# A change to a kernel

A Trainium2 kernel in Tile for eight cores. Each change is traced through the code before it is run; then its result is given, and at the end why.

## The inputs

From the reference program:

~~~python
kernel_name = 'mk_vit_tower_d1_tok_img1024_r4_658b71'
~~~

The reference program's inputs, by name, type and shape, before any split over the cores:

~~~text
x: bfloat16 [32, 3, 64, 64]
L0_tok_W: bfloat16 [256, 768]
L0_tok_b: bfloat16 [256]
L0_attn_w_q: bfloat16 [256, 1024]
L0_attn_w_k: bfloat16 [256, 1024]
L0_attn_w_v: bfloat16 [256, 1024]
L0_attn_w_u: bfloat16 [1024, 256]
L0_attn_b_u: bfloat16 [256]
L0_ffn_router_weight: bfloat16 [32, 256]
L0_ffn_e_score_bias: bfloat16 [32]
L0_ffn_gate_up_proj: bfloat16 [32, 256, 256]
L0_ffn_down_proj: bfloat16 [32, 256, 128]
L0_ffn_shared_gate_w: bfloat16 [256, 256]
L0_ffn_shared_up_w: bfloat16 [256, 256]
L0_ffn_shared_down_w: bfloat16 [256, 256]
~~~

## The kernel

This version passes the check below.

~~~python
import concourse.bass as bass
from concourse import mybir
BF = mybir.dt.bfloat16
FH = mybir.dt.float16
F32 = mybir.dt.float32
I32 = mybir.dt.int32
ALU = mybir.AluOpType
ACT = mybir.ActivationFunctionType
AX = mybir.AxisListType
ENG = mybir.EngineType
GROUPS = [list(range(8))]
LN64 = 4.1588830833596715
def input_shard_spec():
    c = ("core_a", "core_b", "hbm")
    return {
        "x": (c, None, None, None),
        "L0_ffn_gate_up_proj": (c, None, None),
        "L0_ffn_down_proj": (c, None, None),
    }
def kernel(tc, ins, outs):
    nc = tc.nc
    out = outs[0]
    vcopy, scopy = nc.vector.tensor_copy, nc.scalar.copy
    with (
        tc.sbuf_pool(name="sb", bufs=1) as sb,
        tc.psum_pool(name="ps", bufs=6) as psp,
        tc.psum_pool(name="fp", bufs=1) as fpp,
        tc.psum_pool(name="wp", bufs=1) as wpp,
        tc.manual_schedule(engines={ENG.PE, ENG.Activation, ENG.DVE, ENG.SP, ENG.Pool}),
    ):
        def tile(shape, dt, name):
            return sb.tile(shape, dt, name=name)
        def ps(shape, dt=F32):
            return psp.tile(shape, dt, name="mm", tag="mm")
        def tp(shape, dt=BF):
            return psp.tile(shape, dt, name="tps", tag="mm")
        nc.scalar.preload_act_table_set("natural_log_exp_and_others")
        w_sb = tile([128, 2, 768], BF, "w_sb")
        wsrc = ins["L0_tok_W"][:, :].rearrange("(j p) f -> p j f", p=128)
        nc.sync.dma_start(out=w_sb[:, 0], in_=wsrc[:, 0])
        x_sb = tile([48, 4, 256], BF, "x_sb")
        nc.sync.dma_start(out=x_sb[:], in_=ins["x"][:, :, :, :].rearrange("b c (n r) w -> (c n) b (r w)", r=4))
        nc.sync.dma_start(out=w_sb[:, 1], in_=wsrc[:, 1])
        b_sb = tile([1, 256], BF, "b_sb")
        nc.sync.dma_start(out=b_sb[:], in_=ins["L0_tok_b"][:].unsqueeze(0))
        bu_sb = tile([1, 256], BF, "bu_sb")
        nc.scalar.dma_start(out=bu_sb[:], in_=ins["L0_attn_b_u"][:].unsqueeze(0))
        wqkv = {n: tile([128, 2, 1024], BF, "w" + n) for n in ("q", "k", "v")}
        wu = tile([128, 8, 256], BF, "wu")
        def load_w(n):
            nc.sync.dma_start(out=wqkv[n][:], in_=ins["L0_attn_w_" + n][:, :].rearrange("(j p) f -> p j f", p=128))
        load_w("q")
        load_w("k")
        nc.sync.dma_start(out=wu[:], in_=ins["L0_attn_w_u"][:, :].rearrange("(j p) f -> p j f", p=128))
        load_w("v")
        gu = tile([128, 8, 256], BF, "gu")
        nc.sync.dma_start(out=gu[:], in_=ins["L0_ffn_gate_up_proj"][:, :, :].rearrange("e (j p) h -> p (e j) h", p=128))
        r_sb = tile([32, 256], BF, "r_sb")
        nc.sync.dma_start(out=r_sb[:], in_=ins["L0_ffn_router_weight"][:, :])
        sh = {}
        for n in ("gate", "up", "down"):
            t = tile([128, 2, 256], BF, "sh_" + n)
            nc.sync.dma_start(out=t[:], in_=ins[f"L0_ffn_shared_{n}_w"][:, :].rearrange("(j p) f -> p j f", p=128))
            sh[n] = t
        dn = tile([128, 8, 128], BF, "dn")
        nc.sync.dma_start(out=dn[:], in_=ins["L0_ffn_down_proj"][:, :, :].rearrange("e (j p) i -> p (e j) i", p=128))
        eb_sb = tile([64, 32], BF, "eb_sb")
        nc.sync.dma_start(out=eb_sb[:], in_=ins["L0_ffn_e_score_bias"][:].partition_broadcast(64))
        zt = tile([128, 256], BF, "zt")
        nc.vector.memset(zt[:], 0.0)
        wps = wpp.tile([128, 256], F32, name="wps")
        def warm(n):
            for _ in range(n):
                nc.tensor.matmul(wps[:, 0:128], lhsT=zt[:, 0:128], rhs=zt[:, 0:128], start=True, stop=True)
        warm(21)
        ident = tile([128, 128], BF, "ident")
        nc.gpsimd.memset(ident[:], 1.0)
        nc.gpsimd.affine_select(out=ident[:], in_=ident[:], compare_op=ALU.is_equal, fill=0.0, base=0,
                                pattern=[[-1, 128]], channel_multiplier=1)
        qi = tile([128, 16], I32, "qi")
        ki = tile([128, 16], I32, "ki")
        nc.gpsimd.iota(qi[:], pattern=[[0, 16]], base=0, channel_multiplier=1)
        nc.gpsimd.iota(ki[:], pattern=[[1, 16]], base=0, channel_multiplier=0)
        own = tile([128, 4, 64], BF, "own")
        nc.gpsimd.memset(own[:], 1.0)
        nc.gpsimd.affine_select(out=own[:], in_=own[:], compare_op=ALU.is_ge, fill=0.0, base=0,
                                pattern=[[128, 4], [-8, 64]], channel_multiplier=1)
        nc.gpsimd.affine_select(out=own[:], in_=own[:], compare_op=ALU.is_ge, fill=0.0, base=7,
                                pattern=[[-128, 4], [8, 64]], channel_multiplier=-1)
        pblk = tile([128, 8, 64], FH, "pblk")
        nc.gpsimd.memset(pblk[:], 0.0)
        onesh = tile([128, 128], FH, "onesh")
        nc.vector.memset(onesh[:], 1.0 / 256.0)
        onesb = tile([128, 128], BF, "onesb")
        nc.vector.memset(onesb[:], 1.0 / 256.0)
        eps = tile([128, 1], F32, "eps")
        nc.vector.memset(eps[:], 1e-5)
        ln64 = tile([128, 1], F32, "ln64")
        nc.vector.memset(ln64[:], -LN64)
        ones1 = tile([1, 64], BF, "ones1")
        nc.vector.memset(ones1[:], 1.0)
        pid = nc.vector.partition_id()
        qblk = tile([128, 8, 4, 2, 16], FH, "qblk")
        nc.vector.memset(qblk[:], 0.0)
        identh = tile([128, 128], FH, "identh")
        vcopy(identh[:], ident[:])
        nc.vector.tensor_single_scalar(qi[:], qi[:], 15, op=ALU.bitwise_and)
        mask = tile([128, 16], BF, "mask")
        nc.vector.tensor_tensor(out=mask[:], in0=ki[:], in1=qi[:], op=ALU.is_gt)
        nc.vector.tensor_scalar_mul(mask[:], mask[:], -1.0e30)
        selc = tile([32, 4], BF, "selc")
        vcopy(selc[:], ident[0:32, bass.ds(pid * 4, 4)])
        sel = tile([32, 4, 128], BF, "sel")
        vcopy(sel[:], selc[:].unsqueeze(2).to_broadcast([32, 4, 128]))
        wT = tile([128, 6, 256], BF, "wT")
        def t_w(j, g, eng):
            t = tp([128, 3, 128])
            for i in range(3):
                c = g * 3 + i
                nc.tensor.transpose(t[:, i, :], w_sb[:, j, c * 128:(c + 1) * 128], ident[:])
            eng(wT[:, g * 3:g * 3 + 3, j * 128:(j + 1) * 128], t[:])
        t_w(0, 0, scopy)
        xp = tp([128, 4, 2, 48])
        for r in range(2):
            for b in range(4):
                nc.tensor.transpose(xp[:, b, r, :], x_sb[:, b, r * 128:r * 128 + 128], ident[0:48, 0:48])
        xT = tile([128, 6, 64], BF, "xT")
        for o in range(2):
            src = xp[o * 64:o * 64 + 64].rearrange("p b r (c n) -> p r c b n", c=3)
            for u in (o, 1 - o):
                dst = xT[u * 64:u * 64 + 64].rearrange("p (r k) (b n) -> p r k b n", r=2, b=4)
                for h in range(2):
                    if u == o:
                        vcopy(dst[:, h, o:o + 2], src[:, h, 0:3:2])
                    else:
                        vcopy(dst[:, h, 2 * o], src[:, h, 1])
        t_w(0, 1, scopy)
        t_w(1, 0, scopy)
        t_w(1, 1, vcopy)
        fin = fpp.tile([64, 256], F32, name="fin")
        def fin_patch(c0, c1):
            for c in range(c0, c1):
                nc.tensor.matmul(fin[:], lhsT=xT[:, c, :], rhs=wT[:, c, :], start=False, stop=False)
        hT = ps([128, 2, 64])
        for j in range(2):
            nc.tensor.matmul(hT[:, j, :], lhsT=b_sb[:, j * 128:(j + 1) * 128], rhs=ones1[:], start=True, stop=False)
            for c in range(6):
                nc.tensor.matmul(hT[:, j, :], lhsT=wT[:, c, j * 128:(j + 1) * 128], rhs=xT[:, c, :], start=False, stop=c == 5)
            if j == 1:
                warm(3)
        hT16 = tile([128, 2, 64], FH, "hT16")
        vcopy(hT16[:], hT[:])
        mn = ps([128, 64])
        for k in range(2):
            nc.tensor.matmul(mn[:], lhsT=onesh[:], rhs=hT16[:, k, :], start=k == 0, stop=k == 1)
        nc.tensor.matmul(fin[:], lhsT=ones1[:], rhs=b_sb[:], start=True, stop=False)
        fin_patch(0, 2)
        xc = tile([128, 2, 64], FH, "xc")
        nc.vector.tensor_tensor(out=xc[:], in0=hT16[:], in1=mn[:].unsqueeze(1).to_broadcast([128, 2, 64]), op=ALU.subtract)
        hT32 = tile([128, 2, 64], F32, "hT32")
        scopy(hT32[:], hT[:])
        bum = tile([1, 1], F32, "bum")
        buc = tile([1, 256], FH, "buc")
        nc.scalar.activation(out=buc[:], in_=bu_sb[:], func=ACT.Copy, scale=-1.0 / 256.0, accum_out=bum[:])
        nc.scalar.activation(out=buc[:], in_=bu_sb[:], func=ACT.Identity, bias=bum[:])
        sq = tile([128, 2, 64], BF, "sq")
        nc.vector.tensor_tensor(out=sq[:], in0=xc[:], in1=xc[:], op=ALU.mult)
        sqd = tile([128, 2, 4, 2, 16], BF, "sqd")
        xcb = xc[:].rearrange("p k (b q) -> p (k b) q", b=4).unsqueeze(2).to_broadcast([128, 8, 2, 16])
        nc.gpsimd.tensor_tensor(out=sqd[:].rearrange("p k b r q -> p (k b) r q"), in0=xcb, in1=xcb, op=ALU.mult)
        kT = tile([128, 8, 64], FH, "kT")
        qk = {}
        def proj(n, g):
            dst = ps([128, 4, 64])
            for p in range(4):
                a = g * 4 + p
                for k in range(2):
                    nc.tensor.matmul(dst[:, p, :], lhsT=wqkv[n][:, k, a * 128:(a + 1) * 128], rhs=xc[:, k, :], start=k == 0, stop=k == 1)
            qk[n, g] = dst
        def qevac(g, par, eng):
            sl = slice(par * 64, par * 64 + 64)
            eng(qblk[sl, g * 4:(g + 1) * 4, :, par, :], qk["q", g][sl].rearrange("p a (b q) -> p a b q", b=4))
        proj("q", 0)
        var = ps([128, 64])
        for k in range(2):
            nc.tensor.matmul(var[:], lhsT=onesb[:], rhs=sq[:, k, :], start=k == 0, stop=k == 1)
        proj("q", 1)
        qevac(0, 0, vcopy)
        qevac(0, 1, vcopy)
        rs1 = tile([128, 64], F32, "rs1")
        nc.scalar.activation(out=rs1[:], in_=var[:], func=ACT.Ln, bias=eps[:])
        nc.scalar.activation(out=rs1[:], in_=rs1[:], func=ACT.Exp, scale=-0.5)
        qevac(1, 0, scopy)
        qevac(1, 1, scopy)
        proj("k", 0)
        proj("k", 1)
        for g in range(2):
            nc.vector.tensor_tensor(out=kT[:, g * 4:(g + 1) * 4], in0=qk["k", g][:],
                                    in1=rs1[:].unsqueeze(1).to_broadcast([128, 4, 64]), op=ALU.mult)
        n1 = tile([128, 2, 64], FH, "n1")
        nc.vector.tensor_tensor(out=n1[:], in0=xc[:], in1=rs1[:].unsqueeze(1).to_broadcast([128, 2, 64]), op=ALU.mult)
        sp = ps([128, 8, 16])
        nc.tensor.matmul(sp[:], lhsT=ident[:], rhs=mask[:].unsqueeze(1).to_broadcast([128, 8, 16]), start=True, stop=False)
        vd = ps([128, 1])
        for k in range(2):
            nc.tensor.matmul(vd[:], lhsT=sqd[:, k].rearrange("p b r q -> p (b r q)"), rhs=onesb[:, 0:1], start=k == 0, stop=k == 1)
        fin_patch(2, 3)
        rq = tile([128, 1], F32, "rq")
        nc.scalar.activation(out=rq[:], in_=vd[:], func=ACT.Ln, bias=eps[:])
        nc.scalar.activation(out=rq[:], in_=rq[:], func=ACT.Exp, scale=-0.5, bias=ln64[:])
        for p in range(8):
            for b in range(4):
                nc.tensor.matmul(sp[32 * b:32 * b + 32, p, :], lhsT=qblk[:, p, b].rearrange("p r q -> p (r q)"),
                                 rhs=kT[:, p, b * 16:(b + 1) * 16], start=False, stop=p == 7)
        wmh = tile([128, 8], FH, "wmh")
        half, w = wu[:, 4:8], 256
        while w > 32:
            w //= 2
            nxt = tile([128, 4, w], F32, f"wsum{w}")
            nc.gpsimd.tensor_tensor(out=nxt[:], in0=half[:, :, 0:w], in1=half[:, :, w:2 * w], op=ALU.add)
            half = nxt
        wma = tile([128, 8], F32, "wma")
        wjunk = tile([128, 256], BF, "wjunk")
        def rowsum(p):
            nc.scalar.activation(out=wjunk[:], in_=wu[:, p, :], func=ACT.Copy, accum_out=wma[:, p:p + 1])
        v_sb = tile([64, 1024], FH, "v_sb")
        vps = []
        for hlf in range(2):
            vp = ps([64, 512])
            for k in range(2):
                nc.tensor.matmul(vp[:], lhsT=n1[:, k, :], rhs=wqkv["v"][:, k, hlf * 512:(hlf + 1) * 512], start=k == 0, stop=k == 1)
            vps.append(vp)
        fin_patch(3, 6)
        rowsum(0)
        guT = tile([128, 2, 8, 128], BF, "guT")
        dnT = tile([128, 8, 128], BF, "dnT")
        shT = {n: tile([128, 2, 256], BF, "shT_" + n) for n in ("gate", "up", "down")}
        rT = tile([128, 2, 32], BF, "rT")
        def t_router(eng):
            t = tp([128, 2, 32])
            for k in range(2):
                nc.tensor.transpose(t[:, k, :], r_sb[:, k * 128:(k + 1) * 128], ident[0:32, 0:32])
            eng(rT[:], t[:])
        def t_gu(k, hf, eng):
            t = tp([128, 4, 128])
            for i in range(4):
                nc.tensor.transpose(t[:, i, :], gu[:, hf * 4 + i, k * 128:(k + 1) * 128], ident[:])
            eng(guT[:, k, hf * 4:(hf + 1) * 4], t[:])
        def t_dn(hf, eng):
            t = tp([128, 4, 128])
            for i in range(4):
                nc.tensor.transpose(t[:, i, :], dn[:, hf * 4 + i, :], ident[:])
            eng(dnT[:, hf * 4:(hf + 1) * 4], t[:])
        def t_sh(n, eng):
            t = tp([128, 2, 256])
            for k in range(2):
                for j in range(2):
                    nc.tensor.transpose(t[:, k, j * 128:(j + 1) * 128], sh[n][:, j, k * 128:(k + 1) * 128], ident[:])
            eng(shT[n][:], t[:])
        mx = tile([128, 8], F32, "mx")
        nc.vector.tensor_reduce(out=mx[:], in_=sp[:], axis=AX.X, op=ALU.max)
        sc = tile([128, 8, 16], F32, "sc")
        nc.vector.tensor_tensor(out=sc[:], in0=sp[:], in1=mx[:].unsqueeze(2).to_broadcast([128, 8, 16]), op=ALU.subtract)
        nc.vector.tensor_reduce(out=wma[:, 2:3], in_=wu[:, 2, :], axis=AX.X, op=ALU.add)
        ex = tile([128, 8, 16], F32, "ex")
        nc.scalar.activation(out=ex[:], in_=sc[:], func=ACT.Exp, scale=rq[:])
        rowsum(1)
        for hlf in range(2):
            scopy(v_sb[:, hlf * 512:(hlf + 1) * 512], vps[hlf][:])
        warm(9)
        sm = tile([128, 8], F32, "sm")
        nc.vector.tensor_reduce(out=sm[:], in_=ex[:], axis=AX.X, op=ALU.add)
        nc.vector.reciprocal(sm[:], sm[:])
        for b in (3, 0, 1, 2):
            s = slice(32 * b, 32 * b + 32)
            eng = nc.gpsimd if b == 3 else nc.vector
            eng.tensor_tensor(out=pblk[s, :, b * 16:(b + 1) * 16], in0=ex[s],
                              in1=sm[s].unsqueeze(2).to_broadcast([32, 8, 16]), op=ALU.mult)
        pT = tile([64, 8, 128], FH, "pT")
        nc.vector.tensor_reduce(out=wma[:, 3:4], in_=wu[:, 3, :], axis=AX.X, op=ALU.add)
        nc.vector.tensor_reduce(out=wma[:, 4:8], in_=half[:], axis=AX.X, op=ALU.add)
        nc.vector.tensor_scalar_mul(wmh[:], wma[:], 1.0 / 256.0)
        for g, eng in ((0, vcopy), (1, scopy)):
            t = tp([64, 4, 128], FH)
            for p in range(4):
                nc.tensor.transpose(t[:, p, :], pblk[:, g * 4 + p, :], identh[:])
            eng(pT[:, g * 4:(g + 1) * 4], t[:])
        t_gu(0, 0, vcopy)
        xc32 = tile([128, 2, 64], F32, "xc32")
        nc.vector.tensor_tensor(out=xc32[:], in0=hT32[:], in1=mn[:].unsqueeze(1).to_broadcast([128, 2, 64]), op=ALU.subtract)
        aT = tile([128, 8, 64], FH, "aT")
        for g, eng in ((0, vcopy), (1, scopy)):
            pv = ps([128, 4, 4, 2, 16])
            for p in range(4):
                a = g * 4 + p
                nc.tensor.matmul(pv[:, p].rearrange("p b r q -> p (b r q)"), lhsT=v_sb[:, a * 128:(a + 1) * 128], rhs=pT[:, a, :], start=True, stop=True)
            for par in range(2):
                s = slice(par * 64, par * 64 + 64)
                eng(aT[s, g * 4:(g + 1) * 4, :].rearrange("p a (b q) -> p a b q", b=4), pv[s, :, :, par, :])
        t_gu(1, 0, scopy)
        t_router(vcopy)
        oT = ps([128, 2, 64])
        mo = ps([128, 64])
        def out_part(p0, p1):
            for p in range(p0, p1):
                nc.tensor.matmul(mo[:], lhsT=wmh[:, p:p + 1].to_broadcast([128, 128]), rhs=aT[:, p, :], start=p == 0, stop=p == 7)
            for p in range(p0, p1):
                for j in range(2):
                    nc.tensor.matmul(oT[:, j, :], lhsT=wu[:, p, j * 128:(j + 1) * 128], rhs=aT[:, p, :], start=False, stop=p == 7 and j == 1)
        for j in range(2):
            nc.tensor.matmul(oT[:, j, :], lhsT=buc[:, j * 128:(j + 1) * 128], rhs=ones1[:], start=j == 0, stop=False)
        out_part(0, 4)
        out_part(4, 8)
        t_gu(0, 1, scopy)
        xm = tile([128, 2, 64], F32, "xm")
        nc.vector.tensor_tensor(out=xm[:], in0=xc32[:], in1=mo[:].unsqueeze(1).to_broadcast([128, 2, 64]), op=ALU.subtract)
        h1c = tile([128, 2, 64], F32, "h1c")
        nc.vector.tensor_tensor(out=h1c[:], in0=oT[:], in1=xm[:], op=ALU.add)
        t_gu(1, 1, scopy)
        sq2 = tile([128, 2, 64], BF, "sq2")
        nc.vector.tensor_tensor(out=sq2[:], in0=h1c[:], in1=h1c[:], op=ALU.mult)
        nc.tensor.matmul(fin[:], lhsT=ones1[:], rhs=bu_sb[:], start=False, stop=False)
        def fin_attn(p0, p1):
            for p in range(p0, p1):
                nc.tensor.matmul(fin[:], lhsT=aT[:, p, :], rhs=wu[:, p, :], start=False, stop=False)
        fin_attn(0, 3)
        var2 = ps([128, 64])
        for k in range(2):
            nc.tensor.matmul(var2[:], lhsT=onesb[:], rhs=sq2[:, k, :], start=k == 0, stop=k == 1)
        rs2 = tile([128, 64], F32, "rs2")
        nc.scalar.activation(out=rs2[:], in_=var2[:], func=ACT.Ln, bias=eps[:])
        nc.scalar.activation(out=rs2[:], in_=rs2[:], func=ACT.Exp, scale=-0.5)
        t_sh("gate", vcopy)
        t_dn(0, scopy)
        n2 = tile([128, 2, 64], FH, "n2")
        for k in range(2):
            nc.vector.tensor_tensor(out=n2[:, k], in0=h1c[:, k], in1=rs2[:], op=ALU.mult)
        t_sh("up", vcopy)
        fin_attn(3, 5)
        every = [tile([128, 8, 64], FH, f"every{k}") for k in range(2)]
        comb_all = tile([32, 8, 64], BF, "comb_all")
        with tc.collective(replica_groups=GROUPS, shared_outs=[every[0][:], every[1][:]], sems=2) as cc:
            inc = [cc.remote_dma_broadcast_einops(every[k][:], n2[:, k], remote_sem=cc.sems[k], repeat="R p f -> S p R f") for k in range(2)]
            for k in range(2):
                cc.wait_inc(cc.sems[k], inc[k], acquire=[every[k][:]])
        lp = ps([64, 32])
        for k in range(2):
            nc.tensor.matmul(lp[:], lhsT=n2[:, k, :], rhs=rT[:, k, :], start=k == 0, stop=k == 1)
        nmx = tile([64, 1], F32, "nmx")
        nc.vector.tensor_reduce(out=nmx[:], in_=lp[:], axis=AX.X, op=ALU.max, negate=True)
        re = tile([64, 32], F32, "re")
        rsum = tile([64, 1], F32, "rsum")
        nc.scalar.activation(out=re[:], in_=lp[:], func=ACT.Exp, bias=nmx[:], accum_out=rsum[:])
        nc.scalar.preload_act_table_set("silu_and_others")
        t_dn(1, vcopy)
        fin_attn(5, 8)
        corr = tile([64, 32], F32, "corr")
        nc.vector.scalar_tensor_tensor(out=corr[:], in0=eb_sb[:], scalar=rsum[:], in1=re[:], op0=ALU.mult, op1=ALU.add)
        top = tile([64, 8], F32, "top")
        nc.vector.max(out=top[:], in_=corr[:])
        nc.vector.memset(top[:, 6:8], 3.0e38)
        repl = tile([64, 32], F32, "repl")
        nc.vector.match_replace(out=repl[:], in_to_replace=top[:], in_values=corr[:], imm_value=-3.0e38)
        num = tile([64, 32], F32, "num")
        ssum = tile([64, 1], F32, "ssum")
        nc.vector.scalar_tensor_tensor(out=num[:], in0=repl[:], scalar=-3.0e38, in1=re[:], op0=ALU.is_le, op1=ALU.mult, accum_out=ssum[:])
        den = tile([64, 1], F32, "den")
        nc.vector.tensor_scalar(out=den[:], in0=rsum[:], scalar1=1e-12, scalar2=ssum[:], op0=ALU.mult, op1=ALU.max)
        comb = tile([64, 32], BF, "comb")
        nc.vector.reciprocal(den[:], den[:])
        nc.vector.tensor_scalar_mul(comb[:], num[:], den[:])
        ev = [every[k][:].rearrange("p r t -> p t r") for k in range(2)]
        cv = comb_all[:].rearrange("e r t -> e t r")
        def gate_up_k(dst, e, j, k):
            nc.tensor.matmul(dst[:].rearrange("p (t r) -> p t r", r=8), lhsT=guT[:, k, 2 * e + j, :], rhs=ev[k], start=k == 0, stop=k == 1)
        def gate_up(e):
            res = []
            for j in range(2):
                dst = ps([128, 512])
                for k in range(2):
                    gate_up_k(dst, e, j, k)
                res.append(dst)
            return res
        def act_mul(e, gup):
            sg = tile([128, 512], BF, f"sg{e}")
            nc.scalar.activation(out=sg[:], in_=gup[0][:], func=ACT.Silu)
            t1 = tile([128, 512], BF, f"t1{e}")
            nc.vector.tensor_tensor(out=t1[:], in0=sg[:], in1=gup[1][:], op=ALU.mult)
            return t1
        def weight(e):
            wb = ps([128, 512])
            nc.tensor.matmul(wb[:].rearrange("p (t r) -> p t r", r=8), lhsT=sel[:, e, :], rhs=cv, start=True, stop=True)
            ws = tile([128, 512], BF, f"ws{e}")
            scopy(ws[:], wb[:])
            return ws
        def weigh(e, t1, ws):
            hm = tile([128, 512], BF, f"hm{e}")
            nc.vector.tensor_tensor(out=hm[:], in0=t1[:], in1=ws[:], op=ALU.mult)
            return hm
        def down(e, hm):
            for c in range(4):
                nc.tensor.matmul(d[c // 2][:, c % 2, :], lhsT=hm[:, c * 128:(c + 1) * 128],
                                 rhs=dnT[:, 2 * e:2 * e + 2, :].rearrange("p j h -> p (j h)"), start=e == 0 and c % 2 == 0, stop=e == 3 and c % 2 == 1)
        gup0 = [ps([128, 512]) for _ in range(2)]
        gup1 = [ps([128, 512]) for _ in range(2)]
        gate_up_k(gup0[0], 0, 0, 0)
        gate_up_k(gup0[1], 0, 1, 0)
        gate_up_k(gup0[0], 0, 0, 1)
        gate_up_k(gup0[1], 0, 1, 1)
        gate_up_k(gup1[0], 1, 0, 0)
        gate_up_k(gup1[0], 1, 0, 1)
        ct = tp([32, 64])
        nc.tensor.transpose(ct[:], comb[:], ident[0:64, 0:64])
        for k in range(2):
            gate_up_k(gup1[1], 1, 1, k)
        cT = tile([32, 64], BF, "cT")
        vcopy(cT[:], ct[:])
        with tc.collective(replica_groups=GROUPS, shared_outs=[comb_all[:]], sems=1) as cc:
            (r1,) = cc.sems
            i1 = cc.remote_dma_broadcast_einops(comb_all[:], cT[:], remote_sem=r1, repeat="R p f -> S p R f")
            cc.wait_inc(r1, i1, acquire=[comb_all[:]])
        t10 = act_mul(0, gup0)
        t11 = act_mul(1, gup1)
        sgu = ps([128, 4, 64])
        for h, w in ((0, shT["gate"]), (1, shT["up"])):
            for j in range(2):
                for k in range(2):
                    nc.tensor.matmul(sgu[:, 2 * h + j, :], lhsT=w[:, k, j * 128:(j + 1) * 128], rhs=n2[:, k, :], start=k == 0, stop=k == 1)
        t_sh("down", scopy)
        gup2 = gate_up(2)
        ssg = tile([128, 2, 64], F32, "ssg")
        nc.scalar.activation(out=ssg[:], in_=sgu[:, 0:2], func=ACT.Silu)
        shm = tile([128, 2, 64], BF, "shm")
        nc.vector.tensor_tensor(out=shm[:], in0=ssg[:], in1=sgu[:, 2:4], op=ALU.mult)
        t12 = act_mul(2, gup2)
        w0 = weight(0)
        hm0 = weigh(0, t10, w0)
        w1 = weight(1)
        hm1 = weigh(1, t11, w1)
        gup3 = gate_up(3)
        t13 = act_mul(3, gup3)
        w2 = weight(2)
        w3 = weight(3)
        hm2 = weigh(2, t12, w2)
        hm3 = weigh(3, t13, w3)
        d = [ps([128, 2, 256]) for _ in range(2)]
        down(0, hm0)
        down(1, hm1)
        for j in range(2):
            nc.tensor.matmul(fin[:], lhsT=shm[:, j, :], rhs=shT["down"][:, j, :], start=False, stop=j == 1)
        h2 = tile([64, 256], F32, "h2")
        scopy(h2[:], fin[:])
        down(2, hm2)
        down(3, hm3)
        part = [tile([128, 2, 256], BF, f"part{g}") for g in range(2)]
        recv = [tile([128, 2, 256], BF, f"recv{g}") for g in range(2)]
        scopy(part[0][:], d[0][:])
        vcopy(part[1][:], d[1][:])
        with tc.collective(replica_groups=GROUPS, shared_outs=[recv[0][:], recv[1][:]], sems=2) as cc:
            inc = [cc.remote_dma_broadcast_einops(recv[g][:], part[g][:], remote_sem=cc.sems[g], rearrange="R (t S) c h -> S (t R) c h") for g in range(2)]
            for g in range(2):
                cc.wait_inc(cc.sems[g], inc[g], acquire=[recv[g][:]])
        warm(10)
        mine = [tile([32, 256], BF, f"mine{g}") for g in range(2)]
        for g in range(2):
            rows = slice(32 * g, 32 * g + 32)
            fs = ps([64, 256])
            for c in (2 * g, 2 * g + 1):
                nc.tensor.matmul(fs[rows], lhsT=own[:, c, rows], rhs=recv[g][:, c % 2, :], start=c % 2 == 0, stop=c % 2 == 1)
            nc.vector.tensor_tensor(out=mine[g][:], in0=fs[rows], in1=h2[rows], op=ALU.add)
        fin_all = [tile([32, 8, 256], BF, f"fin_all{g}") for g in range(2)]
        with tc.collective(replica_groups=GROUPS, shared_outs=[fin_all[0][:], fin_all[1][:]], sems=2) as cc:
            inc = [cc.remote_dma_broadcast_einops(fin_all[g][:], mine[g][:], remote_sem=cc.sems[g], repeat="R p f -> S p R f") for g in range(2)]
            for g in range(2):
                cc.wait_inc(cc.sems[g], inc[g], acquire=[fin_all[g][:]])
        dst = out[:, :, :].rearrange("(r b) n h -> (b n) r h", r=8)
        for g, eng in ((0, nc.sync), (1, nc.scalar)):
            eng.dma_start(out=dst[32 * g:32 * g + 32], in_=fin_all[g][:])
~~~

## The check

Each version is built for the chip and then run in the instruction-level simulator with its race detector on. The run must end, and the outputs must be finite and agree with the reference within bounds. A version can fail by a data race, a semaphore race, a deadlock, NaN or inf, wrong values, a read of memory that it has not written, or a refusal by the build. The simulator fills memory that was never written with NaN and refuses most reads of bytes that still belong to an earlier tile. Tile gives a tile its slot at its first write; tiles of one tag take their slots in the order in which the code first writes them, while other ready work may be reordered; a deadlock over slots is found when the kernel is built. The race detector takes semaphore waits and drains, with what follows from them, as order. Queue order serves between TensorE's matmuls and transposes, except in the row-tile case below; on another engine it does not order a compute instruction's write after an earlier compute instruction's read, whatever the distance. It also counts as data races, when nothing orders them, two engines on one PSUM bank and 32-partition quadrant, reads included; two matmuls from different row tiles of one tiling mode into one bank and quadrant; and two Pool instructions in which different Q7 cores both read or both write the same 16 partitions, the cores being counted from each operand's start partition. A wait on an engine's compute instruction covers its earlier compute instructions. Most reads of SBUF or PSUM bytes last written under another tensor's name are refused, padding included.

## Change 1, to the kernel above

~~~diff
--- before.py
+++ after.py
@@ -110,8 +110,9 @@
         nc.vector.tensor_scalar_mul(mask[:], mask[:], -1.0e30)
         selc = tile([32, 4], BF, "selc")
         vcopy(selc[:], ident[0:32, bass.ds(pid * 4, 4)])
-        sel = tile([32, 4, 128], BF, "sel")
-        vcopy(sel[:], selc[:].unsqueeze(2).to_broadcast([32, 4, 128]))
+        sel = tile([128, 4, 128], BF, "sel")
+        nc.gpsimd.memset(sel[32:128], 0.0)
+        vcopy(sel[0:32], selc[:].unsqueeze(2).to_broadcast([32, 4, 128]))
         wT = tile([128, 6, 256], BF, "wT")
         def t_w(j, g, eng):
             t = tp([128, 3, 128])
@@ -214,7 +215,7 @@
                                  rhs=kT[:, p, b * 16:(b + 1) * 16], start=False, stop=p == 7)
         wmh = tile([128, 8], FH, "wmh")
         half, w = wu[:, 4:8], 256
-        while w > 32:
+        while w > 64:
             w //= 2
             nxt = tile([128, 4, w], F32, f"wsum{w}")
             nc.gpsimd.tensor_tensor(out=nxt[:], in0=half[:, :, 0:w], in1=half[:, :, w:2 * w], op=ALU.add)
@@ -230,7 +231,7 @@
             for k in range(2):
                 nc.tensor.matmul(vp[:], lhsT=n1[:, k, :], rhs=wqkv["v"][:, k, hlf * 512:(hlf + 1) * 512], start=k == 0, stop=k == 1)
             vps.append(vp)
-        fin_patch(3, 6)
+        fin_patch(3, 4)
         rowsum(0)
         guT = tile([128, 2, 8, 128], BF, "guT")
         dnT = tile([128, 8, 128], BF, "dnT")
@@ -261,13 +262,15 @@
         nc.vector.tensor_reduce(out=mx[:], in_=sp[:], axis=AX.X, op=ALU.max)
         sc = tile([128, 8, 16], F32, "sc")
         nc.vector.tensor_tensor(out=sc[:], in0=sp[:], in1=mx[:].unsqueeze(2).to_broadcast([128, 8, 16]), op=ALU.subtract)
-        nc.vector.tensor_reduce(out=wma[:, 2:3], in_=wu[:, 2, :], axis=AX.X, op=ALU.add)
+        xlo = tile([128, 2, 64], FH, "xlo")
+        xc32 = tile([128, 2, 64], F32, "xc32")
+        nc.vector.tensor_tensor(out=xc32[:], in0=hT32[:], in1=mn[:].unsqueeze(1).to_broadcast([128, 2, 64]), op=ALU.subtract)
         ex = tile([128, 8, 16], F32, "ex")
         nc.scalar.activation(out=ex[:], in_=sc[:], func=ACT.Exp, scale=rq[:])
         rowsum(1)
         for hlf in range(2):
             scopy(v_sb[:, hlf * 512:(hlf + 1) * 512], vps[hlf][:])
-        warm(9)
+        warm(2)
         sm = tile([128, 8], F32, "sm")
         nc.vector.tensor_reduce(out=sm[:], in_=ex[:], axis=AX.X, op=ALU.add)
         nc.vector.reciprocal(sm[:], sm[:])
@@ -276,19 +279,21 @@
             eng = nc.gpsimd if b == 3 else nc.vector
             eng.tensor_tensor(out=pblk[s, :, b * 16:(b + 1) * 16], in0=ex[s],
                               in1=sm[s].unsqueeze(2).to_broadcast([32, 8, 16]), op=ALU.mult)
+        nc.vector.tensor_reduce(out=wma[:, 2:3], in_=wu[:, 2, :], axis=AX.X, op=ALU.add)
+        wsum32 = tile([128, 4, 32], F32, "wsum32")
+        nc.gpsimd.tensor_tensor(out=xlo[:], in0=xc32[:], in1=xc[:], op=ALU.subtract)
+        nc.gpsimd.tensor_tensor(out=wsum32[:], in0=half[:, :, 0:32], in1=half[:, :, 32:64], op=ALU.add)
+        nc.vector.tensor_reduce(out=wma[:, 3:4], in_=wu[:, 3, :], axis=AX.X, op=ALU.add)
         pT = tile([64, 8, 128], FH, "pT")
-        nc.vector.tensor_reduce(out=wma[:, 3:4], in_=wu[:, 3, :], axis=AX.X, op=ALU.add)
-        nc.vector.tensor_reduce(out=wma[:, 4:8], in_=half[:], axis=AX.X, op=ALU.add)
-        nc.vector.tensor_scalar_mul(wmh[:], wma[:], 1.0 / 256.0)
         for g, eng in ((0, vcopy), (1, scopy)):
             t = tp([64, 4, 128], FH)
             for p in range(4):
                 nc.tensor.transpose(t[:, p, :], pblk[:, g * 4 + p, :], identh[:])
             eng(pT[:, g * 4:(g + 1) * 4], t[:])
-        t_gu(0, 0, vcopy)
-        xc32 = tile([128, 2, 64], F32, "xc32")
-        nc.vector.tensor_tensor(out=xc32[:], in0=hT32[:], in1=mn[:].unsqueeze(1).to_broadcast([128, 2, 64]), op=ALU.subtract)
-        aT = tile([128, 8, 64], FH, "aT")
+        fin_patch(4, 6)
+        t_gu(0, 0, scopy)
+        nc.vector.tensor_reduce(out=wma[:, 4:8], in_=wsum32[:], axis=AX.X, op=ALU.add)
+        nc.vector.tensor_scalar_mul(wmh[:], wma[:], -1.0 / 256.0)
         for g, eng in ((0, vcopy), (1, scopy)):
             pv = ps([128, 4, 4, 2, 16])
             for p in range(4):
@@ -297,33 +302,27 @@
             for par in range(2):
                 s = slice(par * 64, par * 64 + 64)
                 eng(aT[s, g * 4:(g + 1) * 4, :].rearrange("p a (b q) -> p a b q", b=4), pv[s, :, :, par, :])
-        t_gu(1, 0, scopy)
+        t_gu(1, 0, vcopy)
         t_router(vcopy)
+        warm(4)
         oT = ps([128, 2, 64])
-        mo = ps([128, 64])
-        def out_part(p0, p1):
-            for p in range(p0, p1):
-                nc.tensor.matmul(mo[:], lhsT=wmh[:, p:p + 1].to_broadcast([128, 128]), rhs=aT[:, p, :], start=p == 0, stop=p == 7)
-            for p in range(p0, p1):
-                for j in range(2):
-                    nc.tensor.matmul(oT[:, j, :], lhsT=wu[:, p, j * 128:(j + 1) * 128], rhs=aT[:, p, :], start=False, stop=p == 7 and j == 1)
+        for src in (xc, xlo):
+            nc.tensor.matmul(oT[:], lhsT=identh[:], rhs=src[:], start=src is xc, stop=False)
         for j in range(2):
-            nc.tensor.matmul(oT[:, j, :], lhsT=buc[:, j * 128:(j + 1) * 128], rhs=ones1[:], start=j == 0, stop=False)
-        out_part(0, 4)
-        out_part(4, 8)
-        t_gu(0, 1, scopy)
-        xm = tile([128, 2, 64], F32, "xm")
-        nc.vector.tensor_tensor(out=xm[:], in0=xc32[:], in1=mo[:].unsqueeze(1).to_broadcast([128, 2, 64]), op=ALU.subtract)
-        h1c = tile([128, 2, 64], F32, "h1c")
-        nc.vector.tensor_tensor(out=h1c[:], in0=oT[:], in1=xm[:], op=ALU.add)
-        t_gu(1, 1, scopy)
+            nc.tensor.matmul(oT[:, j, :], lhsT=buc[:, j * 128:(j + 1) * 128], rhs=ones1[:], start=False, stop=False)
+        for p in range(8):
+            for j in range(2):
+                for w in (wmh[:, p:p + 1].to_broadcast([128, 128]), wu[:, p, j * 128:(j + 1) * 128]):
+                    nc.tensor.matmul(oT[:, j, :], lhsT=w, rhs=aT[:, p, :], start=False, stop=p == 7 and j == 1 and w.dtype == BF)
+        t_gu(0, 1, vcopy)
+        t_gu(1, 1, vcopy)
         sq2 = tile([128, 2, 64], BF, "sq2")
-        nc.vector.tensor_tensor(out=sq2[:], in0=h1c[:], in1=h1c[:], op=ALU.mult)
+        nc.scalar.activation(out=sq2[:], in_=oT[:], func=ACT.Square)
         nc.tensor.matmul(fin[:], lhsT=ones1[:], rhs=bu_sb[:], start=False, stop=False)
         def fin_attn(p0, p1):
             for p in range(p0, p1):
                 nc.tensor.matmul(fin[:], lhsT=aT[:, p, :], rhs=wu[:, p, :], start=False, stop=False)
-        fin_attn(0, 3)
+        fin_attn(0, 1)
         var2 = ps([128, 64])
         for k in range(2):
             nc.tensor.matmul(var2[:], lhsT=onesb[:], rhs=sq2[:, k, :], start=k == 0, stop=k == 1)
@@ -334,11 +333,12 @@
         t_dn(0, scopy)
         n2 = tile([128, 2, 64], FH, "n2")
         for k in range(2):
-            nc.vector.tensor_tensor(out=n2[:, k], in0=h1c[:, k], in1=rs2[:], op=ALU.mult)
+            nc.vector.tensor_tensor(out=n2[:, k], in0=oT[:, k], in1=rs2[:], op=ALU.mult)
         t_sh("up", vcopy)
-        fin_attn(3, 5)
+        fin_attn(1, 3)
         every = [tile([128, 8, 64], FH, f"every{k}") for k in range(2)]
-        comb_all = tile([32, 8, 64], BF, "comb_all")
+        comb_all = tile([128, 8, 64], BF, "comb_all")
+        nc.gpsimd.memset(comb_all[32:128], 0.0)
         with tc.collective(replica_groups=GROUPS, shared_outs=[every[0][:], every[1][:]], sems=2) as cc:
             inc = [cc.remote_dma_broadcast_einops(every[k][:], n2[:, k], remote_sem=cc.sems[k], repeat="R p f -> S p R f") for k in range(2)]
             for k in range(2):
@@ -352,8 +352,12 @@
         rsum = tile([64, 1], F32, "rsum")
         nc.scalar.activation(out=re[:], in_=lp[:], func=ACT.Exp, bias=nmx[:], accum_out=rsum[:])
         nc.scalar.preload_act_table_set("silu_and_others")
-        t_dn(1, vcopy)
-        fin_attn(5, 8)
+        t_dn(1, scopy)
+        sgu = ps([128, 4, 64])
+        for h, w in ((0, shT["gate"]), (1, shT["up"])):
+            for j in range(2):
+                for k in range(2):
+                    nc.tensor.matmul(sgu[:, 2 * h + j, :], lhsT=w[:, k, j * 128:(j + 1) * 128], rhs=n2[:, k, :], start=k == 0, stop=k == 1)
         corr = tile([64, 32], F32, "corr")
         nc.vector.scalar_tensor_tensor(out=corr[:], in0=eb_sb[:], scalar=rsum[:], in1=re[:], op0=ALU.mult, op1=ALU.add)
         top = tile([64, 8], F32, "top")
@@ -415,19 +419,14 @@
             gate_up_k(gup1[1], 1, 1, k)
         cT = tile([32, 64], BF, "cT")
         vcopy(cT[:], ct[:])
-        with tc.collective(replica_groups=GROUPS, shared_outs=[comb_all[:]], sems=1) as cc:
+        with tc.collective(replica_groups=GROUPS, shared_outs=[comb_all[0:32]], sems=1) as cc:
             (r1,) = cc.sems
-            i1 = cc.remote_dma_broadcast_einops(comb_all[:], cT[:], remote_sem=r1, repeat="R p f -> S p R f")
-            cc.wait_inc(r1, i1, acquire=[comb_all[:]])
+            i1 = cc.remote_dma_broadcast_einops(comb_all[0:32], cT[:], remote_sem=r1, repeat="R p f -> S p R f")
+            cc.wait_inc(r1, i1, acquire=[comb_all[0:32]])
         t10 = act_mul(0, gup0)
         t11 = act_mul(1, gup1)
-        sgu = ps([128, 4, 64])
-        for h, w in ((0, shT["gate"]), (1, shT["up"])):
-            for j in range(2):
-                for k in range(2):
-                    nc.tensor.matmul(sgu[:, 2 * h + j, :], lhsT=w[:, k, j * 128:(j + 1) * 128], rhs=n2[:, k, :], start=k == 0, stop=k == 1)
+        gup2 = gate_up(2)
         t_sh("down", scopy)
-        gup2 = gate_up(2)
         ssg = tile([128, 2, 64], F32, "ssg")
         nc.scalar.activation(out=ssg[:], in_=sgu[:, 0:2], func=ACT.Silu)
         shm = tile([128, 2, 64], BF, "shm")
@@ -446,21 +445,22 @@
         d = [ps([128, 2, 256]) for _ in range(2)]
         down(0, hm0)
         down(1, hm1)
+        down(2, hm2)
+        down(3, hm3)
+        fin_attn(3, 8)
         for j in range(2):
             nc.tensor.matmul(fin[:], lhsT=shm[:, j, :], rhs=shT["down"][:, j, :], start=False, stop=j == 1)
-        h2 = tile([64, 256], F32, "h2")
-        scopy(h2[:], fin[:])
-        down(2, hm2)
-        down(3, hm3)
         part = [tile([128, 2, 256], BF, f"part{g}") for g in range(2)]
         recv = [tile([128, 2, 256], BF, f"recv{g}") for g in range(2)]
         scopy(part[0][:], d[0][:])
         vcopy(part[1][:], d[1][:])
+        h2 = tile([64, 256], F32, "h2")
+        scopy(h2[:], fin[:])
         with tc.collective(replica_groups=GROUPS, shared_outs=[recv[0][:], recv[1][:]], sems=2) as cc:
             inc = [cc.remote_dma_broadcast_einops(recv[g][:], part[g][:], remote_sem=cc.sems[g], rearrange="R (t S) c h -> S (t R) c h") for g in range(2)]
             for g in range(2):
                 cc.wait_inc(cc.sems[g], inc[g], acquire=[recv[g][:]])
-        warm(10)
+        warm(3)
         mine = [tile([32, 256], BF, f"mine{g}") for g in range(2)]
         for g in range(2):
             rows = slice(32 * g, 32 * g + 32)
~~~

### Trace

1. Hunks in order:
 - `sel` grows to [128, 4, 128]; Pool zeroes rows 32..127 and DVE fills rows 0..31.
 - The Pool halving loop stops at w=64.
 - `fin_patch(3, 6)` becomes (3, 4), with (4, 6) placed later.
 - `xc32` moves before `ex`; `xlo` (fp16) is new.
 - `wsum32` becomes an explicit Pool tile, and the wma reductions move.
 - `wmh` changes sign.
 - `mo`, `xm` and `h1c` go. `oT` (tag "mm") now takes xc, xlo, buc, -mean and wu·a.
 - `sq2` becomes an ACT Square of PSUM; `n2` reads `oT`.
 - Evacuation engines change; the `fin_attn` split becomes (0,1), (1,3), (3,8).
 - `comb_all` grows to 128 partitions with a Pool memset, and its collective covers rows 0:32.
 - `sgu` moves ahead of gup0; gup2 goes before `t_sh("down")`.
 - `down(2)`, `down(3)` and the h2 copy are reordered; warm counts change.

2. `sel` and `comb_all`: are all bytes that `weight` reads written under their own names? `lhsT=sel[:, e, :]` now has K=128. Rows 0..31 come from `vcopy(sel[0:32], ...)` and rows 32..127 from `nc.gpsimd.memset(sel[32:128], 0.0)`. The rhs `cv` covers 128 rows of comb_all: rows 0..31 arrive through the collective with `acquire=[comb_all[0:32]]`, and rows 32..127 through `memset(comb_all[32:128], 0.0)`. The extra products are 0·0, so no NaN enters. Both memsets have a matching reader that Tile tracks. The remote writes touch rows 0..31 only and are disjoint from the memset.

3. Are those memsets legal on Pool? Each starts at partition 32 and spans 96 partitions in SBUF. The Trainium skill does not say that a start at 32 limits the count, nor that it does not. For the Q7 rule, cores counted from start 32 give core 0 partitions 32..47. A Pool write that starts at 0, such as `memset(pblk[:], 0.0)`, has core 2 on those same partitions, whatever the tile, so such a pair counts unless something orders the two. The legality of the span remains the open item.

4. The row sums. w runs 256→128→64, then the loop ends with `half` = wsum64, [128, 4, 64]. `wsum32` adds columns 0:32 and 32:64, giving [128, 4, 32], and `wma[:, 4:8]` reduces that. The name wsum32 is no longer produced by the loop, so it is not doubled. Columns 0 and 1 come from rowsum(0) and rowsum(1), 2 and 3 from DVE. All eight are written before `wmh`.

5. Does the new `oT` equal the old h1c? Old: oT + xc32 − mo, with mo = mean weights · aT. New: `lhsT=identh` on xc with `start=src is xc` (True first), then xlo with False. Since xlo = xc32 − xc, the two sum to xc32 up to fp16 rounding of a small residue. buc follows with start=False. Then for p=0, j=0: the wmh broadcast (−mean) and wu; the same up to p=7, j=1, where stop falls on the BF operand only, which is the last. The start matmul writes all 128 columns, and no second start hits that bank, so the PSUM page's rule that `first_mm` clears a whole bank does no harm. Values agree.

6. Operands of these additions. identh and xc are both fp16; wmh fp16 against aT fp16 and wu bf16 against aT fp16 both occurred before. `xlo` on Pool reads two SBUF tiles, fp32 and fp16, with no PSUM operand. `n2` takes one PSUM input (oT) and one SBUF input (rs2). The ACT Square reads PSUM and writes SBUF; the Trainium skill lists Square as a function, and a missing table would be loaded before the activation. `src` and `w` are rebound, but no later closure reads the old values.

7. Is oT read by ACT and DVE at once, which would collide on a bank? sq2 (ACT) feeds var2 on PE, then rs2 on ACT, and n2 needs rs2. The DVE read therefore follows the ACT read by data, and no PE write to oT is left by then.

8. `xc32` moved: hT32 is copied on ACT before `buc`, and mn is complete before xc. DVE runs it after `sc`, before Pool's xlo. Pool order is pblk b=3, xlo, wsum32, none of which waits on anything later. DVE's `wma[:, 4:8]` waits on wsum32 only. No cycle appears.

9. Six "mm" slots: does the longer life of oT deadlock? From oT on: oT, t_gu(0,1), t_gu(1,1), var2, t_sh gate, t_dn(0) make six. `t_sh("up")` then needs a slot; t_gu(0,1) is released by a DVE copy ahead of everything that waits. oT goes free at n2, whose chain oT→sq2→var2→rs2 lies earlier on PE.

10. The moved `sgu`: with lp and t_dn(1) released, live tiles are sgu, gup0 ×2, gup1[0], ct, gup1[1], six in all. gup2's first tile needs one. If slots rotated strictly, it would take sgu's, eighth after lp. That slot is freed only by ssg and shm, and ssg stands on ACT behind the scopy of `t_sh("down")`, whose transposes stand on PE after gup2: a cycle.

11. Is rotation real? In the passing code the order is hT, mn, q0, var, q1, k0, k1, sp. Rotation would give sp the slot of mn, yet mn was released by xc32, which followed `mx` (a reader of sp) on DVE. That code builds, so slots come from those that are free. gup2[0], gup2[1] and the down transposes can take ct's slot, released by `vcopy(cT[:], ct[:])`, which needs nothing from gup2, and the slots of gup0, released by sg0 and t10, also independent. The cycle of step 10 does not form.

12. Later tiles: sgu goes after shm, and gup2 after t12. weight(0) and weight(1) are copied by ACT before gup3 is consumed. d[0] and d[1] find the slots of w0, w1 or gup3, with sg3 ahead of ws2 and ws3 on ACT. `fs` comes after the d copies. No wait points backward.

13. `sgu` earlier reads n2 and shT gate/up, copied by DVE before lp. `fin`: patches 0-2, 2-3, 3-4, 4-6 give six; attention 0-1, 1-3, 3-8 gives eight; shm comes last with stop at j==1. h2 is copied after that, before `mine` uses it. The warm matmuls write only `wps`.

14. Collectives: only the shared_outs slice changes, cT is [32, 64] against comb_all[0:32] of [32, 8, 64], and the semaphore count is the same. The code of `tc.collective` is not printed.

15. Weighing: values, slots, initialisation and orders close. The riskiest new access is the 128-row read in `weight`, closed by the two memsets of rows 32:128. The residual risk is a build refusal of those 96-partition memsets starting at 32, on which the Trainium skill is silent. The forecast is a pass.

Verdict before the run: it passes the check (chance of passing: 70 in 100).

### Result

The version was refused by the build.

~~~text
AssertionError: Memset output 0 (sel_199) accesses 96 partitions starting at partition 32; an SBUF/PSUM operand of a non-DMA instruction must start at partition 0 (up to 128 partitions), 64 (up to 64) or 32 or 96 (up to 32)
~~~

## Trying a fix

Steps 3 and 15 left this open: `memset(sel[32:128], 0.0)` covers 96 partitions from 32, where 32 are allowed. `comb_all[32:128]` repeats it. Each needs pieces 32:64 and 64:128. The change also deletes the line that makes `aT`, which the attention copies still write; it must return.

~~~diff
--- before.py
+++ after.py
@@ -112,5 +112,6 @@
         vcopy(selc[:], ident[0:32, bass.ds(pid * 4, 4)])
         sel = tile([128, 4, 128], BF, "sel")
-        nc.gpsimd.memset(sel[32:128], 0.0)
+        nc.gpsimd.memset(sel[32:64], 0.0)
+        nc.gpsimd.memset(sel[64:128], 0.0)
         vcopy(sel[0:32], selc[:].unsqueeze(2).to_broadcast([32, 4, 128]))
         wT = tile([128, 6, 256], BF, "wT")
@@ -295,4 +296,5 @@
         nc.vector.tensor_reduce(out=wma[:, 4:8], in_=wsum32[:], axis=AX.X, op=ALU.add)
         nc.vector.tensor_scalar_mul(wmh[:], wma[:], -1.0 / 256.0)
+        aT = tile([128, 8, 64], FH, "aT")
         for g, eng in ((0, vcopy), (1, scopy)):
             pv = ps([128, 4, 4, 2, 16])
@@ -339,5 +341,6 @@
         every = [tile([128, 8, 64], FH, f"every{k}") for k in range(2)]
         comb_all = tile([128, 8, 64], BF, "comb_all")
-        nc.gpsimd.memset(comb_all[32:128], 0.0)
+        nc.gpsimd.memset(comb_all[32:64], 0.0)
+        nc.gpsimd.memset(comb_all[64:128], 0.0)
         with tc.collective(replica_groups=GROUPS, shared_outs=[every[0][:], every[1][:]], sems=2) as cc:
             inc = [cc.remote_dma_broadcast_einops(every[k][:], n2[:, k], remote_sem=cc.sems[k], repeat="R p f -> S p R f") for k in range(2)]
~~~

The pieces start at 32 with 32 partitions and at 64 with 64, within the message's limits, and zero all 96 rows without touching the remote writes' rows. `aT` regains its old shape and type before its first write. The remaining risk is a fault that the refusal hid, in the `oT` group, the moved `sgu` or the Pool order. The slots recounted from the code close, so a pass is likelier than not. Chance of passing: 72 in 100.

The patched version passed the check.

The pass confirms both cures together: legal memset pieces for `sel` and `comb_all`, and the restored `aT`; no printed run tested either alone, and the patched version was not run on a chip. It cures the fault and keeps the change whole, at the price of two more Pool instructions. The pieces share no bytes with `vcopy(sel[0:32], ...)` or the broadcast, so they need no order against those writes. The split at 64 is the one with the fewest pieces, not the only legal one: 32:64, 64:96 and 96:128 also keep to the message's limits. The printed code shows no other place to mend.

## Why change 1 failed

The build's message states the rule: the start partition of a non-DMA operand bounds its count. Before the change `sel` and `comb_all` had 32 partitions, and both were filled whole, by a copy and a broadcast, so no operand on these two tiles had to start above partition 0.

The second rule is Python's: a name must be assigned before it is used. The change drops the creation of `aT` and adds it nowhere, so tracing would have ended at its first use once the memsets were legal.

On a chip. The build refuses this version, so no program exists and nothing reaches a chip.

The trace in hindsight. Step 3 stopped short. It had the right numbers, start 32 and 96 partitions, but left the legality as "the open item", and step 15 still forecast a pass. A warning was visible in the code: other slices starting off 0 stay short, such as `slice(32 * b, 32 * b + 32)` and `slice(par * 64, par * 64 + 64)`, with 32 partitions from 32 and 64 from 64.

No step visited the deleted `aT = tile([128, 8, 64], FH, "aT")`. Step 1 lists hunks but not that line. Step 5 used `aT` in its sums, and step 6 said that the pairings of `wmh` and `wu` with it "both occurred before"; neither asked where it is created. Step 15's claim that the values close was therefore false.

Step 14 was too narrow, though without effect on the refusal: the destination of the broadcast and the slice in `acquire=` change along with `shared_outs`. A search of the changed code for an assignment to `aT` finds none, which by itself would have made the forecast a build refusal.

To carry over. When a change makes a compute instruction work on a partition slice that does not start at 0, check start and count against the message's limits: 128 from 0, 64 from 64, 32 from 32 or 96. When a hunk deletes a tile's creation, search for every later use of that name.
